# A change to a kernel

A Trainium2 kernel in raw Bass. Each change is traced through the code before it is run; then its result is given, and at the end why.

## The inputs

From the reference program:

~~~python
kernel_name = 'mk_perceiver_d1_seqx_r2_6fbb17'
~~~

The reference program's inputs, by name, type and shape:

~~~text
x: float32 [4, 128, 512]
ctx_1024: float32 [4, 2048, 512]
L0_xattn_w_proj: float32 [512, 512]
L0_xattn_b_proj: float32 [512]
L0_attn_norm_w: float32 [512]
L0_attn_W_in: float32 [512, 192]
L0_attn_b_in: float32 [192]
L0_attn_W_x: float32 [64, 64]
L0_attn_b_x: float32 [64]
L0_attn_W_dt: float32 [64, 64]
L0_attn_b_dt: float32 [64]
L0_attn_W_out: float32 [64, 512]
L0_attn_b_out: float32 [512]
L0_ffn_gate_w: float32 [8, 512]
L0_ffn_gate_bias: float32 [8]
L0_ffn_w1: float32 [8, 512, 512]
L0_ffn_w3: float32 [8, 512, 512]
L0_ffn_w2: float32 [8, 512, 512]
L0_ffn_sw1: float32 [1024, 512]
L0_ffn_sw3: float32 [1024, 512]
L0_ffn_sw2: float32 [512, 1024]
~~~

## The kernel

This version passes the check below. Parts that the changes do not touch are left out, as marked.

~~~python
import concourse.bass as bass
from concourse import mybir
import numpy as np
F32 = mybir.dt.float32
I32 = mybir.dt.int32
F16 = mybir.dt.float16
U32 = mybir.dt.uint32
ALU = mybir.AluOpType
ACT = mybir.ActivationFunctionType
AX = mybir.AxisListType
P = 128
B = 4
D = 512
C = D // P
S = 2048
J = S // P
HD = 32
HG = P // HD
G = B * C
T = B * P
ST = 64
E = 8
K_TOP = 2
HS = J // 2
MB = HG * HG
KS = 3 * HD
KM = KS + 2
SC = float(HD) ** -0.5
EPS = 1e-5
WS = 16.0
NB = K_TOP * T // P + E - 1
NV = NB - E
STAGES = ([("shared", 0, it) for it in range(C)] + [("shared", 1, 0)] + [("block", k, 0) for k in range(NB)]
          + [("shared", 1, it) for it in range(1, C)])
FRONT = C + 1
STAGE_OF = {(kind, a, it): n for n, (kind, a, it) in enumerate(STAGES)}
def stage_of_block(k):
    return STAGE_OF["block", k, 0]
def seq_of_block(k):
    return 1 if k == 0 else k + 2
def seq_of_stage(n):
    kind, a, _ = STAGES[n]
    return seq_of_block(a) if kind == "block" else 2 * a
def home_of(q):
    return {0: 0, 1: 1, 2: 2}.get(q, (q - 1) % 2)
def splits_at(n):
    kind, k, it = STAGES[n]
    if kind == "shared":
        return {1: [(1, 0)], 2: [(1, 1), (2, 0)], 3: [(2, 1), (1, 2), (2, 2)], 4: [(3, 0), (3, 1)]}.get(n, [])
    return ([(seq_of_block(k + 1), m) for m in (1, 2) if 0 < k < NB - 1] + [(seq_of_block(1), 2)] * (k == 0)
            + [(seq_of_block(k + 2), 0) for _ in range(1) if k + 2 < NB])
def build_program(nc, t, out):
    sb = nc.alloc_sbuf_tensor
    scoped = []
    def temp(name, shape, dt):
        h = nc.sbuf_tensor(name, shape, dt)
        scoped.append(h)
        return h.__enter__()
# ... lines 59 to 72 left out
    eps = sb("eps", [P, 2], F32)
# ... lines 74 to 78 left out
    one = sb("one", [P, P], F32)
    trih = sb("trih", [P, 2, P], F16)
    idf = sb("idf", [P, P], F32)
    idh = sb("idh", [P, P], F16)
    wst = sb("wst", [P, 2, 3, C, D], F32)
    mv = sb("mv", [P, B, 2], F32)
    st6 = sb("st6", [P, B, 6], F32)
    lnv = sb("lnv", [P, 4, B], F32)
    gwh = sb("gwh", [P, C, 2 * E], F16)
    lgs = sb("lgs", [P, 6, B, E], F32)
    top = sb("top", [P, B, 8], F32)
    topi = sb("topi", [P, B, 8], U32)
    topf = sb("topf", [P, B, 8], F32)
    r1 = sb("r1", [P, 3, B], F32)
    oneh = sb("oneh", [P, K_TOP, B, E], F32)
    selh = sb("selh", [P, B, E], F16)
    rk = sb("rk", [P, 4, B, E], F32)
    ex = sb("ex", [P, 6, E], F32)
    exb = sb("exb", [P, NV, E], F32)
    exo = sb("exo", [P, NV], F32)
    exi = sb("exi", [P, NV], I32)
    posf = sb("posf", [P, K_TOP, B], F32)
    posu = sb("posu", [P, K_TOP, B], U32)
    gk = sb("gk", [P, K_TOP, B], F32)
    kt = temp("kt", [P, 2, HG, S // 4], F32)
    kh = temp("kh", [P, 2, HG, S // 4], F16)
    kl = temp("kl", [P, 2, HG, S // 4], F16)
    kstk = temp("kstk", [KM, 2, HG, S], F16)
    v = temp("v", [P, 2, J, P], F32)
    pt = temp("pt", [P, 4, 2, HG, P], F32)
    ps2 = temp("ps2", [P, 4, HG, P], F32)
    xs = temp("xs", [P, 2, HG, KM], F16)
    q1 = temp("q1", [KS, 2, HG, P], F16)
    q2 = temp("q2", [KM, 2, HG, P], F16)
    mx = temp("mx", [P, HG, HG], F32)
    negm = temp("negm", [P, HG, 2], F32)
    rden = temp("rden", [P, P], F32)
    ones = temp("ones", [P, HD], F32)
    for h in reversed(scoped):
        h.__exit__(None, None, None)
    scoped.clear()
    ws = temp("ws", [P, 3, 2, 3, C, D], F16)
    xh = temp("xh", [P, C, T], F16)
    xl = temp("xl", [P, C, T], F16)
    xt = temp("xt", [P, 2, 2 * C, P], F16)
    hf = temp("hf", [P, 2, T], F32)
    hh = temp("hh", [P, 2, T], F16)
    hl = temp("hl", [P, 2, T], F16)
    x1 = temp("x1", [P, B, D], F32)
    x2 = temp("x2", [P, B, D], F32)
# ... lines 129 to 140 left out
    hsn = temp("scan_h", [P, T], F32)
    yst = temp("scan_y", [P, T], F16)
    wo = temp("scan_wo", [P, 2, D], F16)
    for h in reversed(scoped):
        h.__exit__(None, None, None)
    scoped.clear()
    xs_rows = nc.dram_tensor("xs_rows", (NB * P, 2 * D), F16, kind="Internal").ap()
    ys_rows = nc.dram_tensor("ys_rows", (NB * P, D), F32, kind="Internal").ap()
    xg, ye = x[:, 0:3, :].bitcast(F16), xn[:, 0:2, :]
    sil = win[:, :, :].rearrange("p (h c) n -> p h (c n)", h=2)
    bank = nc.alloc_psum_tensor("bank", [P, 8, 512], F32)
    def half_bank(n):
        return bank[:, n, :].bitcast(F16)
    sem = nc.alloc_semaphore
    consts = sem("consts_loaded")
    x_in = sem("x_loaded")
    x0_in = sem("x_first_batch_loaded")
    id_in = sem("identity_and_ones_loaded")
    kt_in = [sem("kt_loaded_0"), sem("kt_loaded_1")]
    v_in = [sem("v_loaded_0"), sem("v_loaded_1")]
    k_rep = [[sem(f"k_stacked_{q}_{h}") for h in range(2)] for q in range(2)]
    split_hi = sem("split_hi")
    split_lo = sem("split_lo")
    lo_dve = sem("split_lo_by_vector")
    ones_set = sem("ones_set")
    zero_set = sem("zero_set")
    chain = sem("vector_chain")
    ln1_var = sem("ln1_var")
    roots = sem("roots")
    xn_done = sem("xn_done")
    xb_done = sem("x_plus_b_proj")
    win_done = sem("win_scaled")
    xs_hi = sem("queries_high")
# ... lines 174 to 177 left out
    q2_done = sem("shifted_copied")
    m_ready = sem("max_ring_filled")
    m_taken = sem("max_ring_taken")
    mx_step = sem("max_step")
    st_done = sem("scores_ready")
    exp_done = sem("exp_done")
    add_done = sem("pair_sums_ready")
# ... lines 185 to 217 left out
    w_in = [[sem(f"w{m}_loaded_{q}") for m in range(3)] for q in range(2)]
# ... lines 219 to 234 left out
    yg_in = [sem(f"expert_rows_gathered_{b}") for b in range(B)]
    eps_set = sem("eps_set")
    wo_hi = sem("w_out_high")
    wo_lo = sem("w_out_low")
    w_hi = [sem(f"w{m}_hi") for m in range(3)]
    w_lo = [sem(f"w{m}_lo") for m in range(3)]
    a_ready = sem("up_gate_ready")
    b_ready = sem("up_value_ready")
    sil_done = sem("silu_done")
    mul_done = sem("mul_done")
    h_hi = sem("h_hi")
    h_lo = sem("h_lo")
    down_done = sem("down_done")
    y_ready = sem("mixture_ready")
    x3_done = sem("x3_done")
    stored = sem("stored")
    MAXIMA = (range(4, 8), range(8, 13), range(13, MB), range(0, 4))
    def block_of(k):
        h, k = divmod(k, 2 * HG)
        return k // 2, 2 * h + k % 2
    def queries_of(j):
        q = xn[:, :, :].rearrange("p b (c n) -> p (b c) n", c=C)[:, j, :].rearrange("p (a d) -> p a d", a=HG)
        return q, xs[:, j % 2, :, :]
    def maxima_in(i, p):
        j = i + 1 + p // 3
        return [(j, k) for k in MAXIMA[p] if j < G]
    def scores_in(i, p):
        return [n for n in (HS * i + 2 * p + 2, HS * i + 2 * p + 3) if n < HS * G]
    CONSTS = [(wproj[:, :, :], "wproj"), (win[:, :, :], "win"), (normw[:, :], "normw"), (bproj[:, :], "bproj"),
              (bout[:, :], "bout"), (wx[:, :], "wx"), (wout[:, :], "wout"), (cols[:, :], "cols"),
              (gwt[:, :, :], "gwt"), (gbias[:, :, :], "gbias"), (iota[:, :], "iota"), (idf[:, :], "idf")]
    block = nc.Block()
    blk = block.__enter__()
    @blk.sync
    def _(sp):
        def load_k(j):
            if j >= 2:
                sp.wait_ge(split_lo, j - 1)
            sp.dma_start(kt[:, j % 2, :, :], t["keysT"][j]).then_inc(kt_in[j % 2], 16)
        def load_v(j):
            if j >= 2:
                sp.wait_ge(pv_done, HS * (j - 1))
            sp.dma_start(v[:, j % 2, :, :], t["vals"][j]).then_inc(v_in[j % 2], 16)
        def copies(j, h, src, rows):
            for row in rows:
                for q in (2 * h, 2 * h + 1):
                    sp.dma_start(kstk[row:row + HD, j % 2, :, q * S // 4:(q + 1) * S // 4],
                                 src[q * HD:(q + 1) * HD, j % 2, :, :]).then_inc(k_rep[j % 2][h], 16)
        def stack(j, h):
            sp.wait_ge(split_lo, j + 1)
            if j >= 2:
                sp.wait_ge(st_done, HS * (j - 2) + HS // 2 * (h + 1))
            copies(j, h, kh, (0, 2 * HD))
            copies(j, h, kl, (HD,))
        sp.dma_start(x[:, 0, :], t["x"][:, 0, :]).then_inc(x0_in, 16)
        load_k(0)
        sp.dma_start(idh[:, :], t["idh"]).then_inc(id_in, 16)
        sp.dma_start(kstk[KS:KM, :, :, :], t["ones"]).then_inc(id_in, 16)
        sp.dma_start(x[:, 1:B, :], t["x"][:, 1:B, :]).then_inc(x_in, 16)
        load_k(1)
        sp.wait_ge(split_hi, 2)
        copies(0, 0, kh, (0, 2 * HD))
        sp.wait_ge(lo_dve, 1)
        sp.wait_ge(split_lo, 1)
        copies(0, 0, kl, (HD,))
        stack(0, 1)
        stack(1, 0)
        load_k(2)
        load_v(0)
        stack(1, 1)
        load_k(3)
        for i in range(G):
            if i + 4 < G:
                load_k(i + 4)
            if i + 1 < G:
                load_v(i + 1)
            if i + 2 < G:
                stack(i + 2, 0)
                stack(i + 2, 1)
            if i == G - 3:
                for dst, name in CONSTS:
                    sp.dma_start(dst, t[name]).then_inc(consts, 16)
            if i == G - 2:
                for u in range(2):
                    for m in range(3):
                        sp.dma_start(wst[:, u, m, :, :], t["ffw"][2 * u, m]).then_inc(w_in[u][m], 16)
        sp.wait_ge(zero_set, 1)
        for k in range(NB):
            sp.dma_start(xs_rows[k * P:(k + 1) * P, :], zero[:, :].bitcast(F16)).then_inc(xs_zero, 16)
        def load_w(q, m, expert):
            sp.wait_ge(w_lo[m], q - 1)
            sp.dma_start(wst[:, q % 2, m, :, :], t["ffw"][expert, m]).then_inc(w_in[q % 2][m], 16)
        for m in range(3):
            load_w(2, m, 1)
        sp.wait_ge(xs_in, 16 * K_TOP * B)
        for m in range(3):
            load_w(3, m, 3)
        for k, m in ((2, 0), (2, 2), (2, 1), (3, 0), (3, 1), (3, 2), (4, 0)):
            load_w(seq_of_block(k), m, 2 + k)
        sp.wait_ge(ove_ready, 1)
        over = [sp.value_load(exi[0:1, j:j + 1], min_val=0, max_val=E - 1) for j in range(NV)]
        def expert_of(k):
            return 2 + k if k < E else over[k - E] + 2
        for k in range(4, NB):
            load_w(seq_of_block(k), 1, expert_of(k))
            load_w(seq_of_block(k), 2, expert_of(k))
            if k + 1 < NB:
                load_w(seq_of_block(k + 1), 0, expert_of(k + 1))
        for b in range(B):
            sp.wait_ge(x3_done, b + 1)
            sp.dma_start(out[b], x1[:, b, :]).then_inc(stored, 16)
        sp.wait_ge(stored, 16 * B)
    NC = 16 * len(CONSTS)
    @blk.scalar
    def _(act):
        def split_keys(j, h):
            heads = slice(h * HG // 2, (h + 1) * HG // 2)
            if h == 0:
                act.wait_ge(kt_in[j % 2], 16 * (j // 2 + 1))
                if j >= 2:
                    for half in range(2):
                        act.wait_ge(k_rep[j % 2][half], 16 * 6 * (j // 2))
            act.activation(kh[:, j % 2, heads, :].rearrange("p a s -> p (a s)"),
                           kt[:, j % 2, heads, :].rearrange("p a s -> p (a s)"), ACT.Copy).then_inc(split_hi, 1)
        def root(ready, count, b0, b1):
            act.wait_ge(ready, count)
            act.activation(lnv[:, 0, b0:b1], mv[:, b0:b1, 1], ACT.Sqrt, bias=eps[:, 0:1]).then_inc(roots, 1)
        def take_queries(j):
            act.wait_ge(qT_ready, j + 1)
            if j >= 2:
                act.wait_ge(m_ready, MB * (j - 1))
            act.activation(q1[:, j % 2, :, :], half_bank(6 + (j + 1) % 2)[0:KS, 512:1024]
                           .rearrange("k (a t) -> k a t", a=HG), ACT.Copy).then_inc(q1_done, 1)
        def take_shifted(j):
            act.wait_ge(sh_ready, j + 1)
            if j >= 2:
                act.wait_ge(st_done, HS * (j - 1))
            act.activation(q2[:, j % 2, :, :], half_bank(6 + j % 2)[0:KM, 512:1024]
                           .rearrange("k (a t) -> k a t", a=HG), ACT.Copy).then_inc(q2_done, 1)
        def queries_high(j):
            q, z = queries_of(j)
            act.wait_ge(xn_done, j // C + 1)
            if j >= 2:
                act.wait_ge(sh_ready, j - 1)
            act.activation(z[:, :, 0:2 * HD].rearrange("p a (r d) -> p a r d", r=2),
                           q.unsqueeze(2).broadcast_to([P, HG, 2, HD]), ACT.Copy).then_inc(xs_hi, 1)
        def exponent(n):
            act.wait_ge(st_done, n + 1)
            if n >= 4:
                act.wait_ge(pv_done, n - 3)
                act.wait_ge(add_done, n - 3)
            act.activation(pt[:, n % 4, :, :, :].rearrange("p j a t -> p (j a t)"),
                           bank[:, 2 * (n % 2):2 * (n % 2) + 2, :].rearrange("p j n -> p (j n)"),
                           ACT.Exp, scale=SC).then_inc(exp_done, 1)
        for h in range(2):
            split_keys(0, h)
        act.wait_ge(eps_set, 2)
        root(ln1_var, 1, 0, 1)
        queries_high(0)
        queries_high(1)
        for h in range(2):
            split_keys(1, h)
        root(ln1_var, B, 1, B)
        take_queries(0)
        take_queries(1)
        for h in range(2):
            split_keys(2, h)
        take_shifted(0)
        exponent(0)
        exponent(1)
        queries_high(2)
        for i in range(G):
            for p in range(HS // 2):
                for n in scores_in(i, p):
                    exponent(n)
                if p == 1 and i + 2 < G:
                    take_queries(i + 2)
                if p < 2 and i + 3 < G:
                    split_keys(i + 3, p)
                if p == 2 and i + 1 < G:
                    take_shifted(i + 1)
                if p == 3 and i + 3 < G:
                    queries_high(i + 3)
        def split_first(m):
            act.wait_ge(w_in[0][m], 16)
            act.activation(ws[:, 0, 0, m, :, :].rearrange("p c n -> p (c n)"),
                           wst[:, 0, m, :, :].rearrange("p c n -> p (c n)"), ACT.Copy, scale=WS).then_inc(w_hi[m], 1)
        def split_high(q, m):
            act.wait_ge(w_in[q % 2][m], 16 * (q // 2 + 1))
            if q >= 3:
                before = C - 1 if q == 3 else stage_of_block(q - 4)
                act.wait_ge((a_ready, b_ready, down_done)[m], before + 1)
            act.activation(ws[:, home_of(q), 0, m, :, :].rearrange("p c n -> p (c n)"),
                           wst[:, q % 2, m, :, :].rearrange("p c n -> p (c n)"), ACT.Copy, scale=WS)\
                .then_inc(w_hi[m], 1)
        def copy_high(b):
            act.wait_ge(h3T_ready, b + 1)
            act.activation(xh[:, :, b * P:(b + 1) * P], bank[:, b, :].rearrange("p (c n) -> p c n", c=C),
                           ACT.Copy).then_inc(xh_done, 1)
        def copy_normed(b):
            act.wait_ge(hnT_ready, b + 1)
            act.activation(hnT[:, :, b * P:(b + 1) * P], bank[:, 4 + b, :].rearrange("p (c n) -> p c n", c=C),
                           ACT.Copy).then_inc(hnT_act, 1)
        for b in range(B):
            root(ln2_var, b + 1, b, b + 1)
# ... lines 440 to 446 left out
        act.wait_ge(consts, NC)
        act.activation(wo[:, 0, :], wout[:, :], ACT.Copy, scale=WS).then_inc(wo_hi, 1)
        copy_normed(B - 1)
        split_first(1)
# ... lines 451 to 464 left out
        for b in range(B):
            act.activation(xr[:, b, 0:D], xn[:, b, :], ACT.Copy).then_inc(xr_hi, 1)
        act.wait_ge(log_sub, 1)
        act.activation(lgs[:, 1, :, :], lgs[:, 0, :, :], ACT.Exp).then_inc(log_exp, 1)
        def silu(n):
            act.wait_ge(a_ready, n + 1)
            if n >= 2:
                act.wait_ge(mul_done, n - 1)
            act.activation(sil[:, n % 2, :], bank[:, 6 if n == 1 else 4, :], ACT.Silu, scale=1.0 / WS)\
                .then_inc(sil_done, 1)
        def hidden_high(n):
            act.wait_ge(mul_done, n + 1)
            if n >= 2:
                act.wait_ge(down_done, n - 1)
            act.activation(hh[:, n % 2, :], hf[:, n % 2, :], ACT.Copy).then_inc(h_hi, 1)
        def copy_out(k):
            act.wait_ge(down_done, stage_of_block(k) + 1)
            if k >= 2:
                act.wait_ge(y_st[k % 2], 16 * (k // 2))
            act.activation(ye[:, k % 2, :], bank[:, 7, :], ACT.Copy, scale=1.0 / WS).then_inc(ye_done, 1)
        for n, (kind, k, it) in enumerate(STAGES):
            todo = splits_at(n)
            silu(n)
            for q, m in todo[:1]:
                split_high(q, m)
            hidden_high(n)
            if n > 0 and STAGES[n - 1][0] == "block":
                copy_out(STAGES[n - 1][1])
            for q, m in todo[1:]:
                split_high(q, m)
    @blk.gpsimd
    def _(pool):
        def split_keys(j, a):
            if a % 2 == 0:
                pool.wait_ge(split_hi, 2 * j + a // 2 + 1)
            low = pool.tensor_tensor(kl[:, j % 2, a, :], kt[:, j % 2, a, :], kh[:, j % 2, a, :], ALU.subtract)
            if a == HG - 1:
                low.then_inc(split_lo, 1)
        pool.memset(ones[:, :], 1.0).then_inc(ones_set, 1)
        pool.memset(one[:, :], 1.0).then_inc(one_set, 1)
        pool.memset(trih[:, 1, :], 1.0).then_inc(one_set, 1)
        pool.memset(eps[:, 0:1], EPS).then_inc(eps_set, 1)
        pool.memset(eps[:, 1:2], EPS * 1e-8).then_inc(eps_set, 1)
        def queries_low(j):
            q, z = queries_of(j)
            pool.wait_ge(xs_hi, j + 1)
            pool.tensor_tensor(z[:, :, 2 * HD:KS], q, z[:, :, 0:HD], ALU.subtract).then_inc(xs_lo, 1)
        for a in range(2, HG):
            split_keys(0, a)
        queries_low(0)
        queries_low(1)
        for j in range(1, 3):
            for a in range(HG):
                split_keys(j, a)
        queries_low(2)
        def pair_sum(n):
            pool.wait_ge(exp_done, n + 1)
            if n >= 4:
                pool.wait_ge(den_done, n - 3)
            pool.tensor_tensor(ps2[:, n % 4, :, :], pt[:, n % 4, 0, :, :], pt[:, n % 4, 1, :, :], ALU.add)\
                .then_inc(add_done, 1)
        def add_bias():
            pool.wait_ge(xn_done, B)
            pool.wait_ge(consts, NC)
            for b in range(B):
                pool.tensor_tensor(x[:, b, :], x[:, b, :], bproj[:, :], ALU.add).then_inc(xb_done, 1)
        for i in range(G):
            for hs in range(HS):
                pair_sum(HS * i + hs)
                if hs in (3, 5) and i + 3 < G:
                    for a in range(hs - 3, hs - 1):
                        split_keys(i + 3, a)
                if hs == HS - 1 and i + 3 < G:
                    queries_low(i + 3)
        add_bias()
# ... lines 540 to 548 left out
        for b in range(B):
            pool.wait_ge(xr_hi, b + 1)
            pool.tensor_tensor(xr[:, b, D:2 * D], xn[:, b, :], xr[:, b, 0:D], ALU.subtract).then_inc(xr_lo, 1)
        def load_x(k):
            if k >= 3:
                pool.wait_ge(xt_ready, k - 2)
            pool.dma_start(xg[:, k % 3, :], xs_rows[k * P:(k + 1) * P, :]).then_inc(xg_in[k % 3], 16)
        def store_y(k):
            pool.wait_ge(ye_done, k + 1)
            pool.dma_start(ys_rows[k * P:(k + 1) * P, :], ye[:, k % 2, :]).then_inc(y_st[k % 2], 16)
# ... lines 559 to 581 left out
    def _(dve):
        links = [0]
        def link(ins):
            links[0] += 1
            ins.then_inc(chain, 1)
            dve.wait_ge(chain, links[0])
        def stats(src, b, done):
            link(dve.bn_stats(st6[:, b, :], src[:, b, :]))
            dve.bn_aggr(mv[:, b, :], st6[:, b, :]).then_inc(done, 1)
        def take_max(j, k):
            a, q = block_of(k)
            dve.wait_ge(m_ready, MB * j + k + 1)
            dve.tensor_reduce(mx[:, a, q:q + 1], bank[:, 4 + k % 2, :], AX.X, ALU.max).then_inc(m_taken, 1)
        def shift(j):
            dve.wait_ge(m_taken, MB * (j + 1))
            z = xs[:, j % 2, :, :]
            dve.tensor_reduce(z[:, :, KS:KS + 1], mx[:, :, :], AX.X, ALU.max, negate=True).then_inc(mx_step, 1)
            dve.tensor_reduce(negm[:, :, 0:1], mx[:, :, :], AX.X, ALU.max, negate=True).then_inc(mx_step, 1)
            dve.wait_ge(mx_step, 4 * j + 1)
            dve.tensor_reduce(negm[:, :, 1:2], z[:, :, KS:KS + 1], AX.X, ALU.max, negate=True).then_inc(mx_step, 1)
            dve.wait_ge(mx_step, 4 * j + 3)
            with nc.allow_low_precision(reason="the sum of two terms is exact and rounded once"):
                dve.tensor_reduce(z[:, :, KS + 1:KM], negm[:, :, :], AX.X, ALU.add).then_inc(mx_step, 1)
        def invert(i):
            dve.wait_ge(den_done, HS * (i + 1))
            if i > 0:
                dve.wait_ge(o_free, i)
            dve.reciprocal(rden[:, :], bank[:, 6 + i % 2, P:2 * P]).then_inc(o_rd, 1)
        def divide(i):
            dve.wait_ge(o_rd, i + 1)
            dve.tensor_tensor(ao[:, i, :], bank[:, 6 + i % 2, 0:P], rden[:, :], ALU.mult).then_inc(o_free, 1)
        def first_norm(b0, b1):
            for b in range(b0, b1):
                stats(x, b, ln1_var)
        def first_normed(b0, b1):
            link(dve.reciprocal(lnv[:, 2, b0:b1], lnv[:, 0, b0:b1]))
            for b in range(b0, b1):
                dve.tensor_scalar(xn[:, b, :], x[:, b, :], mv[:, b, 0:1], lnv[:, 2, b:b + 1], ALU.subtract,
                                  ALU.mult).then_inc(xn_done, 1)
        dve.wait_ge(x0_in, 16)
        first_norm(0, 1)
        dve.wait_ge(split_hi, 1)
        dve.tensor_tensor(kl[:, 0, 0:2, :], kt[:, 0, 0:2, :], kh[:, 0, 0:2, :], ALU.subtract).then_inc(lo_dve, 1)
        dve.wait_ge(roots, 1)
        first_normed(0, 1)
        dve.wait_ge(xn_done, 1)
        dve.wait_ge(x_in, 16)
        first_norm(1, B)
        for k in range(MB):
            take_max(0, k)
        shift(0)
        for j, k in maxima_in(-1, 3):
            take_max(j, k)
        dve.wait_ge(roots, 2)
        first_normed(1, B)
        dve.wait_ge(xn_done, B)
        def scale_win():
            dve.wait_ge(consts, NC)
            for c in range(C):
                dve.tensor_scalar(win[:, c, :], win[:, c, :], normw[:, c:c + 1], None, ALU.mult)\
                    .then_inc(win_done, 1)
        for i in range(G):
            if i == G - 1:
                scale_win()
            for p in range(HS // 2):
                for j, k in maxima_in(i, p):
                    take_max(j, k)
                if p == 0 and i > 0:
                    invert(i - 1)
                    divide(i - 1)
                if p == 2 and i + 1 < G:
                    shift(i + 1)
        invert(G - 1)
        divide(G - 1)
        def split_low(q, m):
            dve.wait_ge(w_hi[m], q + 1)
            dve.scalar_tensor_tensor(ws[:, home_of(q), 1, m, :, :].rearrange("p c n -> p (c n)"),
                                     wst[:, q % 2, m, :, :].rearrange("p c n -> p (c n)"), WS,
                                     ws[:, home_of(q), 0, m, :, :].rearrange("p c n -> p (c n)"),
                                     ALU.mult, ALU.subtract).then_inc(w_lo[m], 1)
        dve.wait_ge(xb_done, B)
        for b in range(B):
# ... lines 664 to 675 left out
        link(dve.tensor_tensor_scan(upper[:, :], one[:, :], idf[:, :], 0.0, ALU.mult, ALU.add))
        dve.tensor_tensor(trih[:, 0, :], upper[:, :], idf[:, :], ALU.subtract).then_inc(tri_done, 1)
        dve.wait_ge(wo_hi, 1)
        dve.scalar_tensor_tensor(wo[:, 1, :], wout[:, :], WS, wo[:, 0, :], ALU.mult, ALU.subtract).then_inc(wo_lo, 1)
        link(dve.tensor_copy(gwh[:, :, 0:E], gwt[:, :, :]))
        dve.tensor_tensor(gwh[:, :, E:2 * E], gwt[:, :, :], gwh[:, :, 0:E], ALU.subtract).then_inc(gw_split, 1)
        split_low(0, 0)
        split_low(0, 1)
# ... lines 684 to 698 left out
        def third_norm(b):
            dve.wait_ge(roots, 11 + b)
            link(dve.reciprocal(lnv[:, 2, b:b + 1], lnv[:, 0, b:b + 1]))
            dve.tensor_scalar(xn[:, b, :], x2[:, b, :], mv[:, b, 0:1], lnv[:, 2, b:b + 1], ALU.subtract,
                              ALU.mult).then_inc(h3_done, 1)
        def split_tokens(b):
            dve.wait_ge(xh_done, b + 1)
            dve.tensor_tensor(xl[:, :, b * P:(b + 1) * P], bank[:, b, :].rearrange("p (c n) -> p c n", c=C),
                              xh[:, :, b * P:(b + 1) * P], ALU.subtract).then_inc(xl_done, 1)
        for b in range(B):
            dve.wait_ge(scan_out, b + 1)
# ... lines 710 to 724 left out
        def over_e(col):
            return r1[:, col, :].unsqueeze(2).broadcast_to([P, B, E])
        link(dve.tensor_reduce(r1[:, 0, :], lg, AX.X, ALU.max))
        dve.tensor_tensor(lgs[:, 0, :, :], lg, over_e(0), ALU.subtract).then_inc(log_sub, 1)
        def choose_experts():
            dve.wait_ge(log_exp, 1)
# ... lines 731 to 743 left out
        def place_tokens():
            ranks = bank[:, 1, 0:B * E].rearrange("p (b e) -> p b e", b=B)
            total = bank[:, 1, B * E:(B + 1) * E]
            limits, order = starts[:, 1:4], iota[:, 0:NV]
            def per_token(row):
                return row.unsqueeze(1).broadcast_to([P, B, E])
            dve.wait_ge(rank_ready, 1)
# ... lines 751 to 774 left out
        def gated(n):
            dve.wait_ge(sil_done, n + 1)
            dve.wait_ge(b_ready, n + 1)
            dve.scalar_tensor_tensor(hf[:, n % 2, :], bank[:, 7 if n == 1 else 5, :], 1.0 / WS, sil[:, n % 2, :],
                                     ALU.mult, ALU.mult).then_inc(mul_done, 1)
        def hidden_low(n):
            dve.wait_ge(h_hi, n + 1)
            dve.tensor_tensor(hl[:, n % 2, :], hf[:, n % 2, :], hh[:, n % 2, :], ALU.subtract).then_inc(h_lo, 1)
        def slots(k):
            dve.wait_ge(xt_ready, k + 1)
            if k >= 2:
                dve.wait_ge(b_ready, stage_of_block(k - 2) + 1)
            dve.tensor_copy(xt[:, k % 2, :, :], half_bank(6).rearrange("p (c n) -> p c n", c=2 * C)).then_inc(xt_done, 1)
        choose_experts()
        def combine(b):
            dve.wait_ge(yg_in[b], 16 * K_TOP)
            link(dve.scalar_tensor_tensor(x2[:, b, :], yg[:, K_TOP * b, :], gk[:, 0, b:b + 1], x2[:, b, :], ALU.mult,
                                          ALU.add))
            link(dve.scalar_tensor_tensor(x2[:, b, :], yg[:, K_TOP * b + 1, :], gk[:, 1, b:b + 1], x2[:, b, :],
                                          ALU.mult, ALU.add))
        def finish(b):
            dve.wait_ge(y_ready, b + 1)
            dve.scalar_tensor_tensor(x1[:, b, :], bank[:, b, :], 1.0 / WS, x2[:, b, :], ALU.mult, ALU.add)\
                .then_inc(x3_done, 1)
        for n, (kind, k, it) in enumerate(STAGES):
# ... lines 800 to 811 left out
            if n == FRONT - 1:
                slots(0)
                slots(1)
            if kind == "block" and k + 2 < NB:
                slots(k + 2)
            for q, m in todo[1:]:
# ... lines 818 to 823 left out
    def _(pe):
        def queries(j):
            pe.wait_ge(xs_lo, j + 1)
            if j >= 3:
                pe.wait_ge(o_free, j - 2)
            for a in range(HG):
                mm = pe.transpose(half_bank(6 + (j + 1) % 2)[0:KS, 512 + a * P:512 + (a + 1) * P],
                                  xs[:, j % 2, a, 0:KS], idh[:, :])
            mm.then_inc(qT_ready, 1)
        def max_scores(j, k):
            a, q = block_of(k)
            if k == 0:
                pe.wait_ge(q1_done, j + 1)
            if k % (2 * HG) == 0:
                pe.wait_ge(k_rep[j % 2][k // (2 * HG)], 16 * 6 * (j // 2 + 1))
            if j > 0 or k >= 2:
                pe.wait_ge(m_taken, MB * j + k - 1)
            pe.matmul(bank[:, 4 + k % 2, :], q1[:, j % 2, a, :], kstk[0:KS, j % 2, a, q * 512:(q + 1) * 512],
                      start=True, stop=True).then_inc(m_ready, 1)
        def shifted(j):
            pe.wait_ge(mx_step, 4 * j + 4)
            pe.wait_ge(q1_done, min(j + 2, G))
            for a in range(HG):
                mm = pe.transpose(half_bank(6 + j % 2)[0:KM, 512 + a * P:512 + (a + 1) * P], xs[:, j % 2, a, :],
                                  idh[:, :])
            mm.then_inc(sh_ready, 1)
        def scores(n):
            i, hs = divmod(n, HS)
            if hs == 0:
                pe.wait_ge(q2_done, i + 1)
            if n >= 2:
                pe.wait_ge(exp_done, n - 1)
            for j in range(2):
                tile = 2 * hs + j
                for a in range(HG):
                    mm = pe.matmul(bank[:, 2 * (n % 2) + j, a * P:(a + 1) * P],
                                   kstk[:, i % 2, a, tile * P:(tile + 1) * P], q2[:, i % 2, a, :],
                                   start=True, stop=True)
            mm.then_inc(st_done, 1)
        def values(n):
            i, hs = divmod(n, HS)
            pe.wait_ge(exp_done, n + 1)
            if hs == 0:
                pe.wait_ge(v_in[i % 2], 16 * (i // 2 + 1))
                if i >= 2:
                    pe.wait_ge(o_free, i - 1)
            for j in range(2):
                tile = 2 * hs + j
                for a in range(HG):
                    mm = pe.matmul(bank[a * HD:(a + 1) * HD, 6 + i % 2, 0:P], v[:, i % 2, tile, a * HD:(a + 1) * HD],
                                   pt[:, n % 4, j, a, :], start=(tile == 0), stop=(tile == J - 1),
                                   skip_group_check=True)
            mm.then_inc(pv_done, 1)
        def denominators(n):
            i, hs = divmod(n, HS)
            pe.wait_ge(add_done, n + 1)
            for a in range(HG):
                mm = pe.matmul(bank[a * HD:(a + 1) * HD, 6 + i % 2, P:2 * P], ones[:, :], ps2[:, n % 4, a, :],
                               start=False, stop=(hs == HS - 1), skip_group_check=True)
            mm.then_inc(den_done, 1)
        pe.wait_ge(ones_set, 1)
        pe.wait_ge(id_in, 32)
        queries(0)
        queries(1)
        for k in range(MB):
            max_scores(0, k)
        shifted(0)
        def first_products(i, p):
            tenants = maxima_in(i, p)
            for j, k in tenants[0:2]:
                max_scores(j, k)
            for a, n in enumerate(scores_in(i, p)):
                scores(n)
                if p == 1 and a == 0 and i + 2 < G:
                    queries(i + 2)
                for j, k in tenants[2 + a:3 + a]:
                    max_scores(j, k)
            for j, k in tenants[4:]:
                max_scores(j, k)
        def second_products(i, p):
            done = [HS * i + 2 * p, HS * i + 2 * p + 1]
            for n in (done[0] - 2, done[1] - 2):
                if n >= 0:
                    denominators(n)
            for n in done:
                values(n)
        first_products(-1, 3)
        for i in range(G):
            for p in range(3):
                first_products(i, p)
                second_products(i, p)
            if i + 1 < G:
                shifted(i + 1)
            tenants = maxima_in(i, 3)
            for j, k in tenants[0:2]:
                max_scores(j, k)
            second_products(i, 3)
            for a, n in enumerate(scores_in(i, 3)):
                scores(n)
                for j, k in tenants[2 + a:3 + a]:
                    max_scores(j, k)
        denominators(HS * G - 2)
        denominators(HS * G - 1)
        pe.wait_ge(consts, NC)
        pe.wait_ge(exp_done, HS * G)
        def project(b):
            pe.wait_ge(o_free, C * (b + 1))
            for c in range(C):
                mm = pe.matmul(bank[:, b, :], ao[:, C * b + c, :], wproj[:, c, :], start=(c == 0), stop=(c == C - 1))
            mm.then_inc(proj_done, 1)
        def transpose_normed(b):
            pe.wait_ge(hn_done, b + 1)
            for c in range(C):
                mm = pe.transpose(bank[:, 4 + b, c * P:(c + 1) * P], hn[:, b, c * P:(c + 1) * P], idf[:, :])
            mm.then_inc(hnT_ready, 1)
        def scan_in(b0, b1, n, columns, ready):
            pe.wait_ge(hnT_act, b1)
            part = slice(b0 * P, b1 * P)
            for c in range(C):
                mm = pe.matmul(bank[:, n, part], win[:, c, columns], hnT[:, c, part], start=(c == 0),
                               stop=(c == C - 1))
            mm.then_inc(ready, 1)
        UZ, GG = slice(0, 2 * ST), slice(2 * ST, 4 * ST)
# ... lines 947 to 967 left out
        for b in range(B):
# ... lines 969 to 971 left out
            mm.then_inc(scan_out, 1)
        def up(n, it, tokens=slice(0, T), last=True):
            part = slice(it * P, (it + 1) * P)
            home = home_of(seq_of_stage(n))
# ... lines 976 to 999 left out
        def transpose_slots(k):
            pe.wait_ge(xg_in[k % 3], 16 * (k // 3 + 1))
            pe.wait_ge(xt_done, k) if k else pe.wait_ge(mul_done, 2)
            for c in range(2 * C):
                mm = pe.transpose(half_bank(6)[:, c * P:(c + 1) * P], xg[:, k % 3, c * P:(c + 1) * P], idh[:, :])
            mm.then_inc(xt_ready, 1)
        def transpose_tokens(b):
            pe.wait_ge(h3_done, b + 1)
            for c in range(C):
                mm = pe.transpose(bank[:, b, c * P:(c + 1) * P], xn[:, b, c * P:(c + 1) * P], idf[:, :])
            mm.then_inc(h3T_ready, 1)
        FIRST, SECOND = slice(0, T // 2), slice(T // 2, T)
# ... lines 1012 to 1044 left out
        def down(n):
# ... lines 1046 to 1049 left out
            if kind == "shared":
# ... lines 1051 to 1062 left out
                return
            pe.wait_ge(ye_done, k) if k else pe.wait_ge(mul_done, 2)
            for it in range(C):
                part = slice(it * P, (it + 1) * P)
# ... lines 1067 to 1072 left out
        for n, (kind, k, it) in enumerate(STAGES):
            if n < 2:
                continue
            pe.wait_ge(mul_done, n if n > 2 else 1)
            if kind == "shared":
                up(n, it)
# ... lines 1079 to 1092 left out
def kernel(**inputs):
# ... lines 1094 to 1096 left out
    ctx = a["ctx_1024"]
    def rows(w):
        w = w.reshape(*w.shape[:-2], w.shape[-2] // P, P, w.shape[-1])
        return np.moveaxis(w, -2, -3)
    def spread(row):
        return np.broadcast_to(row, (P, *row.shape))
    w1 = np.concatenate([a["ffn_sw1"].reshape(2, D, D), a["ffn_w1"]])
    w3 = np.concatenate([a["ffn_sw3"].reshape(2, D, D), a["ffn_w3"]])
    w2 = np.concatenate([a["ffn_sw2"].reshape(D, 2, D).transpose(1, 0, 2), a["ffn_w2"]])
    ffw = np.stack([rows(w.transpose(0, 2, 1)) for w in (w1, w3, w2)], axis=1)
    cols = np.zeros((P, 4), np.float32)
    cols[:, 0] = a["attn_b_in"][:P]
    for n, part in enumerate((a["attn_b_in"][P:], a["attn_b_x"], a["attn_b_dt"])):
        cols[:, n + 1] = np.concatenate([part, part])
    w_in = a["attn_W_in"]
# ... lines 1112 to 1134 left out
    for name, arr in arrays.items():
        arr = np.ascontiguousarray(arr)
        feed[f"in_{name}"] = arr
        aps[name] = nc.dram_tensor(f"in_{name}", arr.shape, mybir.dt.from_np(arr.dtype), kind="ExternalInput").ap()
    out = nc.dram_tensor("out_0", (B, P, D), F32, kind="ExternalOutput").ap()
# ... lines 1140 to 1143 left out
~~~

## The check

Each version is built for the chip and then run in the instruction-level simulator with its race detector on. The run must end, and the outputs must be finite and agree with the reference within bounds. A version can fail by a data race, a semaphore race, a deadlock, NaN or inf, wrong values, a read of memory that it has not written, or a refusal by the build. The simulator fills memory that was never written with NaN and refuses most reads of bytes that still belong to an earlier tile.

## Change 1, to the kernel above

~~~diff
--- before.py
+++ after.py
@@ -100,10 +100,12 @@
     posf = sb("posf", [P, K_TOP, B], F32)
     posu = sb("posu", [P, K_TOP, B], U32)
     gk = sb("gk", [P, K_TOP, B], F32)
-    kt = temp("kt", [P, 2, HG, S // 4], F32)
-    kh = temp("kh", [P, 2, HG, S // 4], F16)
-    kl = temp("kl", [P, 2, HG, S // 4], F16)
+    kt = temp("kt", [P, 2, S], F32)
+    kh = temp("kh", [P, 2, S], F16)
+    kl = temp("kl", [P, 2, S], F16)
     kstk = temp("kstk", [KM, 2, HG, S], F16)
+    third = wst[0:KM, 1, :, :, :].rearrange("p m c n -> p (m c n)").bitcast(F16)[:, 0:HG * S]
+    stacks = [kstk[:, 0, :, :], kstk[:, 1, :, :], third.rearrange("p (a s) -> p a s", a=HG)]
     v = temp("v", [P, 2, J, P], F32)
     pt = temp("pt", [P, 4, 2, HG, P], F32)
     ps2 = temp("ps2", [P, 4, HG, P], F32)
@@ -155,10 +157,11 @@
     consts = sem("consts_loaded")
     x_in = sem("x_loaded")
     x0_in = sem("x_first_batch_loaded")
-    id_in = sem("identity_and_ones_loaded")
+    id_in = sem("identity_loaded")
+    ones_in = sem("ones_rows_loaded")
     kt_in = [sem("kt_loaded_0"), sem("kt_loaded_1")]
     v_in = [sem("v_loaded_0"), sem("v_loaded_1")]
-    k_rep = [[sem(f"k_stacked_{q}_{h}") for h in range(2)] for q in range(2)]
+    k_rep = [[sem(f"k_stacked_{q}_{a}") for a in range(HG)] for q in range(3)]
     split_hi = sem("split_hi")
     split_lo = sem("split_lo")
     lo_dve = sem("split_lo_by_vector")
@@ -250,8 +253,7 @@
     stored = sem("stored")
     MAXIMA = (range(4, 8), range(8, 13), range(13, MB), range(0, 4))
     def block_of(k):
-        h, k = divmod(k, 2 * HG)
-        return k // 2, 2 * h + k % 2
+        return divmod(k, S // 512)
     def queries_of(j):
         q = xn[:, :, :].rearrange("p b (c n) -> p (b c) n", c=C)[:, j, :].rearrange("p (a d) -> p a d", a=HG)
         return q, xs[:, j % 2, :, :]
@@ -270,54 +272,63 @@
         def load_k(j):
             if j >= 2:
                 sp.wait_ge(split_lo, j - 1)
-            sp.dma_start(kt[:, j % 2, :, :], t["keysT"][j]).then_inc(kt_in[j % 2], 16)
+            for a in range(HG):
+                sp.dma_start(kt[a * HD:(a + 1) * HD, j % 2, :].rearrange("d (q s) -> d q s", q=4),
+                             t["keysT"][j, :, a, :].rearrange("(q d) s -> d q s", q=4)).then_inc(kt_in[j % 2], 16)
         def load_v(j):
             if j >= 2:
                 sp.wait_ge(pv_done, HS * (j - 1))
             sp.dma_start(v[:, j % 2, :, :], t["vals"][j]).then_inc(v_in[j % 2], 16)
-        def copies(j, h, src, rows):
-            for row in rows:
-                for q in (2 * h, 2 * h + 1):
-                    sp.dma_start(kstk[row:row + HD, j % 2, :, q * S // 4:(q + 1) * S // 4],
-                                 src[q * HD:(q + 1) * HD, j % 2, :, :]).then_inc(k_rep[j % 2][h], 16)
-        def stack(j, h):
+        def copy(j, a, src, row):
+            sp.dma_start(stacks[j % 3][row:row + HD, a, :], src[a * HD:(a + 1) * HD, j % 2, :])\
+                .then_inc(k_rep[j % 3][a], 16)
+        def stack(j):
             sp.wait_ge(split_lo, j + 1)
-            if j >= 2:
-                sp.wait_ge(st_done, HS * (j - 2) + HS // 2 * (h + 1))
-            copies(j, h, kh, (0, 2 * HD))
-            copies(j, h, kl, (HD,))
+            if j >= 3:
+                sp.wait_ge(st_done, HS * (j - 2))
+            for a in range(HG):
+                copy(j, a, kh, 0)
+                copy(j, a, kh, 2 * HD)
+                copy(j, a, kl, HD)
         sp.dma_start(x[:, 0, :], t["x"][:, 0, :]).then_inc(x0_in, 16)
         load_k(0)
         sp.dma_start(idh[:, :], t["idh"]).then_inc(id_in, 16)
-        sp.dma_start(kstk[KS:KM, :, :, :], t["ones"]).then_inc(id_in, 16)
+        sp.wait_ge(kt_in[0], 16 * HG)
         sp.dma_start(x[:, 1:B, :], t["x"][:, 1:B, :]).then_inc(x_in, 16)
+        sp.wait_ge(split_hi, 2)
+        copy(0, 0, kh, 0)
+        copy(0, 0, kh, 2 * HD)
+        sp.wait_ge(lo_dve, 2)
+        sp.wait_ge(split_lo, 1)
+        copy(0, 0, kl, HD)
         load_k(1)
-        sp.wait_ge(split_hi, 2)
-        copies(0, 0, kh, (0, 2 * HD))
-        sp.wait_ge(lo_dve, 1)
-        sp.wait_ge(split_lo, 1)
-        copies(0, 0, kl, (HD,))
-        stack(0, 1)
-        stack(1, 0)
+        for a in range(1, HG):
+            copy(0, a, kh, 0)
+            copy(0, a, kh, 2 * HD)
+            copy(0, a, kl, HD)
+        sp.dma_start(kstk[KS:KM, :, :, :], t["ones"]).then_inc(ones_in, 16)
+        sp.dma_start(stacks[2][KS:KM, :, :], t["ones"][:, 0, :, :]).then_inc(ones_in, 16)
         load_k(2)
         load_v(0)
-        stack(1, 1)
+        stack(1)
         load_k(3)
+        stack(2)
         for i in range(G):
             if i + 4 < G:
                 load_k(i + 4)
             if i + 1 < G:
                 load_v(i + 1)
-            if i + 2 < G:
-                stack(i + 2, 0)
-                stack(i + 2, 1)
+            if i + 3 < G:
+                stack(i + 3)
             if i == G - 3:
                 for dst, name in CONSTS:
                     sp.dma_start(dst, t[name]).then_inc(consts, 16)
             if i == G - 2:
-                for u in range(2):
-                    for m in range(3):
-                        sp.dma_start(wst[:, u, m, :, :], t["ffw"][2 * u, m]).then_inc(w_in[u][m], 16)
+                for m in range(3):
+                    sp.dma_start(wst[:, 0, m, :, :], t["ffw"][0, m]).then_inc(w_in[0][m], 16)
+        sp.wait_ge(st_done, HS * (G - 1))
+        for m in range(3):
+            sp.dma_start(wst[:, 1, m, :, :], t["ffw"][2, m]).then_inc(w_in[1][m], 16)
         sp.wait_ge(zero_set, 1)
         for k in range(NB):
             sp.dma_start(xs_rows[k * P:(k + 1) * P, :], zero[:, :].bitcast(F16)).then_inc(xs_zero, 16)
@@ -348,14 +359,13 @@
     @blk.scalar
     def _(act):
         def split_keys(j, h):
-            heads = slice(h * HG // 2, (h + 1) * HG // 2)
+            part = slice(h * S // 2, (h + 1) * S // 2)
             if h == 0:
-                act.wait_ge(kt_in[j % 2], 16 * (j // 2 + 1))
+                act.wait_ge(kt_in[j % 2], 16 * HG * (j // 2 + 1))
                 if j >= 2:
-                    for half in range(2):
-                        act.wait_ge(k_rep[j % 2][half], 16 * 6 * (j // 2))
-            act.activation(kh[:, j % 2, heads, :].rearrange("p a s -> p (a s)"),
-                           kt[:, j % 2, heads, :].rearrange("p a s -> p (a s)"), ACT.Copy).then_inc(split_hi, 1)
+                    for a in range(HG):
+                        act.wait_ge(k_rep[(j - 2) % 3][a], 16 * 3 * ((j - 2) // 3 + 1))
+            act.activation(kh[:, j % 2, part], kt[:, j % 2, part], ACT.Copy).then_inc(split_hi, 1)
         def root(ready, count, b0, b1):
             act.wait_ge(ready, count)
             act.activation(lnv[:, 0, b0:b1], mv[:, b0:b1, 1], ACT.Sqrt, bias=eps[:, 0:1]).then_inc(roots, 1)
@@ -386,19 +396,20 @@
             act.activation(pt[:, n % 4, :, :, :].rearrange("p j a t -> p (j a t)"),
                            bank[:, 2 * (n % 2):2 * (n % 2) + 2, :].rearrange("p j n -> p (j n)"),
                            ACT.Exp, scale=SC).then_inc(exp_done, 1)
+        act.wait_ge(eps_set, 2)
+        act.activation(r1[:, 0, 0:2], eps[:, :], ACT.Sqrt)
         for h in range(2):
             split_keys(0, h)
-        act.wait_ge(eps_set, 2)
         root(ln1_var, 1, 0, 1)
         queries_high(0)
         queries_high(1)
-        for h in range(2):
-            split_keys(1, h)
-        root(ln1_var, B, 1, B)
         take_queries(0)
         take_queries(1)
-        for h in range(2):
-            split_keys(2, h)
+        root(ln1_var, B, 1, B)
+        act.activation(r1[:, 1, 0:2], eps[:, :], ACT.Exp)
+        for j in range(1, 3):
+            for h in range(2):
+                split_keys(j, h)
         take_shifted(0)
         exponent(0)
         exponent(1)
@@ -494,28 +505,28 @@
                 split_high(q, m)
     @blk.gpsimd
     def _(pool):
-        def split_keys(j, a):
-            if a % 2 == 0:
-                pool.wait_ge(split_hi, 2 * j + a // 2 + 1)
-            low = pool.tensor_tensor(kl[:, j % 2, a, :], kt[:, j % 2, a, :], kh[:, j % 2, a, :], ALU.subtract)
-            if a == HG - 1:
+        def split_keys(j, c):
+            part = slice(c * 512, (c + 1) * 512)
+            if c % 2 == 0 or j == 0:
+                pool.wait_ge(split_hi, 2 * j + c // 2 + 1)
+            low = pool.tensor_tensor(kl[:, j % 2, part], kt[:, j % 2, part], kh[:, j % 2, part], ALU.subtract)
+            if c == 3:
                 low.then_inc(split_lo, 1)
+        pool.memset(eps[:, 0:1], EPS).then_inc(eps_set, 1)
+        pool.memset(eps[:, 1:2], EPS * 1e-8).then_inc(eps_set, 1)
         pool.memset(ones[:, :], 1.0).then_inc(ones_set, 1)
         pool.memset(one[:, :], 1.0).then_inc(one_set, 1)
         pool.memset(trih[:, 1, :], 1.0).then_inc(one_set, 1)
-        pool.memset(eps[:, 0:1], EPS).then_inc(eps_set, 1)
-        pool.memset(eps[:, 1:2], EPS * 1e-8).then_inc(eps_set, 1)
         def queries_low(j):
             q, z = queries_of(j)
             pool.wait_ge(xs_hi, j + 1)
             pool.tensor_tensor(z[:, :, 2 * HD:KS], q, z[:, :, 0:HD], ALU.subtract).then_inc(xs_lo, 1)
-        for a in range(2, HG):
-            split_keys(0, a)
+        split_keys(0, 3)
         queries_low(0)
         queries_low(1)
         for j in range(1, 3):
-            for a in range(HG):
-                split_keys(j, a)
+            for c in range(4):
+                split_keys(j, c)
         queries_low(2)
         def pair_sum(n):
             pool.wait_ge(exp_done, n + 1)
@@ -620,15 +631,19 @@
                                   ALU.mult).then_inc(xn_done, 1)
         dve.wait_ge(x0_in, 16)
         first_norm(0, 1)
-        dve.wait_ge(split_hi, 1)
-        dve.tensor_tensor(kl[:, 0, 0:2, :], kt[:, 0, 0:2, :], kh[:, 0, 0:2, :], ALU.subtract).then_inc(lo_dve, 1)
+        for h, part in ((0, slice(0, 1024)), (1, slice(1024, 1536))):
+            dve.wait_ge(split_hi, h + 1)
+            dve.tensor_tensor(kl[:, 0, part], kt[:, 0, part], kh[:, 0, part], ALU.subtract).then_inc(lo_dve, 1)
         dve.wait_ge(roots, 1)
         first_normed(0, 1)
         dve.wait_ge(xn_done, 1)
         dve.wait_ge(x_in, 16)
         first_norm(1, B)
-        for k in range(MB):
-            take_max(0, k)
+        for k in range(0, MB, 2):
+            a, q = block_of(k)
+            dve.wait_ge(m_ready, k + 2)
+            pair = 2 * (k // 2 % 3)
+            dve.tensor_reduce(mx[:, a, q:q + 2], bank[:, pair:pair + 2, :], AX.X, ALU.max).then_inc(m_taken, 2)
         shift(0)
         for j, k in maxima_in(-1, 3):
             take_max(j, k)
@@ -834,11 +849,14 @@
             a, q = block_of(k)
             if k == 0:
                 pe.wait_ge(q1_done, j + 1)
-            if k % (2 * HG) == 0:
-                pe.wait_ge(k_rep[j % 2][k // (2 * HG)], 16 * 6 * (j // 2 + 1))
-            if j > 0 or k >= 2:
+            if q == 0:
+                pe.wait_ge(k_rep[j % 3][a], 16 * 3 * (j // 3 + 1))
+            if j > 0:
                 pe.wait_ge(m_taken, MB * j + k - 1)
-            pe.matmul(bank[:, 4 + k % 2, :], q1[:, j % 2, a, :], kstk[0:KS, j % 2, a, q * 512:(q + 1) * 512],
+            elif k >= 6 and k % 2 == 0:
+                pe.wait_ge(m_taken, k - 4)
+            home = 4 + k % 2 if j > 0 else k % 6
+            pe.matmul(bank[:, home, :], q1[:, j % 2, a, :], stacks[j % 3][0:KS, a, q * 512:(q + 1) * 512],
                       start=True, stop=True).then_inc(m_ready, 1)
         def shifted(j):
             pe.wait_ge(mx_step, 4 * j + 4)
@@ -857,7 +875,7 @@
                 tile = 2 * hs + j
                 for a in range(HG):
                     mm = pe.matmul(bank[:, 2 * (n % 2) + j, a * P:(a + 1) * P],
-                                   kstk[:, i % 2, a, tile * P:(tile + 1) * P], q2[:, i % 2, a, :],
+                                   stacks[i % 3][:, a, tile * P:(tile + 1) * P], q2[:, i % 2, a, :],
                                    start=True, stop=True)
             mm.then_inc(st_done, 1)
         def values(n):
@@ -882,7 +900,7 @@
                                start=False, stop=(hs == HS - 1), skip_group_check=True)
             mm.then_inc(den_done, 1)
         pe.wait_ge(ones_set, 1)
-        pe.wait_ge(id_in, 32)
+        pe.wait_ge(id_in, 16)
         queries(0)
         queries(1)
         for k in range(MB):
@@ -907,7 +925,11 @@
                     denominators(n)
             for n in done:
                 values(n)
-        first_products(-1, 3)
+        pe.wait_ge(ones_in, 32)
+        scores(0)
+        scores(1)
+        for j, k in maxima_in(-1, 3):
+            max_scores(j, k)
         for i in range(G):
             for p in range(3):
                 first_products(i, p)
~~~

### Trace

1. The hunks in diff order.
   - kt, kh, kl become [P, 2, S]. `third` is an F16 view of `wst[0:KM, 1]`, and `stacks` holds three key stacks.
   - `id_in` loses the ones rows to `ones_in`. `k_rep` becomes 3 x HG.
   - `block_of` becomes `divmod(k, 4)`.
   - SP: load_k issues four DMAs, one per head. `copy` and `stack` go per head, the prologue is reordered, stack runs three ahead, and the wst[1] load moves behind a st_done wait.
   - ACT: column halves, k_rep waits per head, two dummy activations into r1, take_queries moved earlier.
   - Pool: column quarters, eps memsets first, only quarter 3 of group 0.
   - DVE: two lo_dve parts, paired maxima over banks 0 to 5.
   - PE: max banks k % 6 for j = 0, stacks, `id_in` 16, ones_in 32, scores(0) and scores(1) before the maxima of group 1.

2. Shapes and layout. `wst[0:KM,1]` holds 3*4*512 = 6144 fp32 = 12288 F16 per partition, and `third` takes HG*S = 8192 of them. The SBUF total does not grow: kt is 2*2048 as before. The old layout put keysT row q*32+d, head a, column s at `kstk[row+d, a, q*512+s]`. The new load puts it at `kt[a*32+d, q*512+s]` through "(q d) s -> d q s", and `copy` moves 32 partitions to `stacks[..][row+d, a, :]`. The address is the same, and each DMA steps partitions in dim 0 only on the SBUF side.

3. kt_in counts. Four DMAs of 16 make 64 per group, and ACT waits `16 * HG * (j // 2 + 1)`: 64 for j = 0, 128 for j = 2, 512 for j = 14. Can group 2's DMAs fill group 0's wait? load_k(2) stands after `split_lo` 1, which follows both splits of group 0, so only full counts meet the waits. DVE also reads kt slot 0. SP waits `lo_dve` 2 before load_k(2), so that read is covered.

4. Group 0's low parts. DVE covers 0:1024 after split_hi 1 and 1024:1536 after split_hi 2. Pool covers 1536:2048: `c % 2 == 0 or j == 0` makes it wait split_hi 0+1+1 = 2. The whole row is written. SP waits lo_dve 2 and split_lo 1 before any copy from kl. Pool's reuse of kl slot 0 for j = 2 waits split_hi 5, which ACT raises only after `k_rep[0][a]` has reached 48 for all a, so the copies are done reading.

5. k_rep. Three copies per head give 48 per stack. PE waits `16 * 3 * (j // 3 + 1)` at q == 0: j = 0 needs 48 in slot 0, j = 3 needs 96, j = 15 needs 288. ACT for j waits on group j-2: j = 5 waits slot 0 at 96, which is stack 3. Could stack(j+1), in the same slot as j-2, satisfy that wait early? It needs split_lo j+2, which needs ACT's split j+1, issued after that wait. The race closes there.

6. Stack reuse. stack(3) rewrites slot 0 after `st_done` HS*1 = 8, when all scores of group 0 have completed. Its maxima precede those on PE, and matmuls complete in program order by the Trainium skill's page "TensorE: Matmul & The Clock Gate". stack(15) waits 104 and rewrites slot 0 of group 12. stack(14) fills `third` after 96, when group 11 is done.

7. `third` against the weight loads. At i = 14 SP writes only `wst[:, 0]`. `wst[:, 1]` is written after `st_done` HS*15 = 120, the end of group 14, its last user in `third` (14 % 3 = 2). Group 15 uses slot 0. load_w(3) still waits for w_lo. Closed.

8. Ones rows. Both DMAs add to ones_in, total 32. PE waits 32 before scores(0), the first read of rows 96:98. max_scores reads 0:KS only. Copies touch rows 0:96, so these rows stay. `t["ones"][:, 0, :, :]` is [2, HG, S] and fits.

9. PSUM for j = 0. PE k = 6 writes bank 0, held by k = 0; it waits m_taken 2, the first pair's increment. k = 14 writes bank 2, held by k = 8; it waits 10, the fifth pair. Odd k follows its even partner. DVE pair k = 6 reads banks 0 and 1 after m_ready 8: `2 * (3 % 3)` = 0. k = 10 gives 2*(5 % 3) = 4, matching 10 % 6. The output `mx[:, a, q:q + 2]` has q 0 or 2 and input [P, 2, 512] reduced on X, which is consistent.

10. Handing banks 0 to 5 on. scores(0) writes banks 0 and 1, last held by k = 12 and 13, with no exp_done wait for n < 2. `shifted(0)` before it waits mx_step 4, which DVE raises only after `m_taken` 16. The same covers banks 2 and 3. max_scores(1, 0) waits m_taken 15, met at 16, and bank 4's last tenant k = 10 is taken. max_scores(1, 2) waits 17, raised by take_max(1, 0). Counts rejoin the old sequence.

11. The increment itself: `.then_inc(m_taken, 2)` on a compute instruction. The Trainium skill's opening page, "Trainium Kernel Development and Optimization", lists among its constraints that compute semaphores go up by 1. Does that refuse the build? The printed code offers no other compute increment above 1, and the skill does not say that a builder check exists. `then_inc` takes a count. This remains a small open risk of refusal; arithmetically the waits are exact.

12. Prologue deadlock check. SP: x0, load_k(0), idh, wait kt_in[0] 64, x, wait split_hi 2 (ACT needs eps_set, now first on Pool), lo_dve 2 (DVE needs x0 and split_hi), split_lo 1. ACT: root 1, queries_high(0) and (1) on xn_done 1, take_queries on qT_ready 1 and 2. PE reaches queries(0) with ones_set and id_in 16, and xs_lo comes from Pool after split_keys(0, 3). ACT's root(ln1_var, B) needs x_in, already issued. split_keys(1) needs load_k(1), and split_keys(2) needs load_k(2) behind copies that wait on nothing later. stack(1) and stack(2) follow from split_lo 2 and 3. take_shifted(0) then releases scores(0). No cycle.

13. Steady state. At SP i = 0, stack(3) waits split_lo 4, from ACT's splits at i = 0, p = 0 and 1, and st_done 8, reached by PE at p = 2. PE first needs stack 3 at i = 1, p = 3. A middle trip, i = 6: stack(9) needs st_done 56 and is needed at i = 7, p = 3. load_v(8) after it needs pv_done 56, and values(64) comes at i = 8. No cycle; the last, stack(15) at i = 12, needs 104 and is needed at i = 13.

14. Dummy activations. They read eps after eps_set 2 and write `r1[:, 0, 0:2]` and `r1[:, 1, 0:2]`. ACT's queue is strict FIFO by the skill's ScalarE queue statement on the PSUM page, and later ACT increments such as `roots` precede DVE's r1 writes. roots is not raised by them, so waits 1 and 2 keep their meaning. The r1 values are overwritten by the tensor_reduce before the logits use them.

15. Remaining waits. The removed `first_products(-1, 3)` issued scores 0 and 1 and maxima 0 to 3 of group 1; all reappear. DVE's take order is still 0 to 3. CONSTS at i = 13 come after split_lo 16 and pv_done 104; their declarations lie partly in lines left out, so an alias is not claimed.

16. Weighing. No fault is established. The riskiest new access is `third` inside wst[1], closed by `sp.wait_ge(st_done, HS * (G - 1))`; the reuse of banks 0 to 3 is closed by mx_step 4. What remains is the increment of 2 and the larger semaphore count, neither shown to be refused. The expected result is a pass.

Verdict before the run: it passes the check (chance of passing: 83 in 100).

### Result

The version passed the check. It also gave the right result on a Trainium2 chip.

## Why change 1 passed

A near version failed with a semaphore race:

~~~text
SemaphoreRace: SP (I-79) increments semaphore 103:identity_and_ones_loaded from 16 to 32 and is not ordered after PE (I-3686)'s wait for it >= 16, which can be met by SP (I-57) (incremented it to 16) and also by this update: on hardware the wait may pass after either.
~~~

From that version to this one:

~~~diff
--- before.py
+++ after.py
@@ -158,5 +158,6 @@
     x_in = sem("x_loaded")
     x0_in = sem("x_first_batch_loaded")
-    id_in = sem("identity_and_ones_loaded")
+    id_in = sem("identity_loaded")
+    ones_in = sem("ones_rows_loaded")
     kt_in = [sem("kt_loaded_0"), sem("kt_loaded_1")]
     v_in = [sem("v_loaded_0"), sem("v_loaded_1")]
@@ -306,6 +307,6 @@
             copy(0, a, kh, 2 * HD)
             copy(0, a, kl, HD)
-        sp.dma_start(kstk[KS:KM, :, :, :], t["ones"]).then_inc(id_in, 16)
-        sp.dma_start(stacks[2][KS:KM, :, :], t["ones"][:, 0, :, :]).then_inc(id_in, 16)
+        sp.dma_start(kstk[KS:KM, :, :, :], t["ones"]).then_inc(ones_in, 16)
+        sp.dma_start(stacks[2][KS:KM, :, :], t["ones"][:, 0, :, :]).then_inc(ones_in, 16)
         load_k(2)
         load_v(0)
@@ -925,5 +926,5 @@
             for n in done:
                 values(n)
-        pe.wait_ge(id_in, 48)
+        pe.wait_ge(ones_in, 32)
         scores(0)
         scores(1)
~~~

The easiest place to break is the split of `id_in`. PE now starts before the ones rows are loaded, on `pe.wait_ge(id_in, 16)`, because `queries(0)` needs only the identity. The ones rows are loaded much later on SP, and `scores(0)` is the first to read rows KS:KM.

What keeps it right is the separate semaphore: `t["ones"]` increments `ones_in` twice, and PE waits `ones_in` for 32. So `id_in` has one increment of 16 and `ones_in` has two that are both required; no wait can be met by a different set of increments.

The near version put both ones DMAs on `id_in` and waited 48 before `scores(0)`. Its message names SP I-79, raising the semaphore from 16 to 32, as not ordered after PE I-3686's wait for 16, which SP I-57 was meant to meet. I-57 is likely the idh load and I-79 the first ones load. The rule behind the message: a wait must not be reachable through a later increment that is ordered neither after the wait nor after the increments that the wait counted. The skill's DMA page supplies the mechanism: a DMA runs on up to 16 engines that finish independently, and the semaphore counts them, so two DMAs in flight on one semaphore can mix.

A new memory reuse, `third` in `wst[0:KM, 1]`, is held by `sp.wait_ge(st_done, HS * (G - 1))`.

The trace in hindsight. The forecast was right. Steps 7, 8 and 10 closed the main memory risks; step 8 counted `ones_in` to 32 but did not ask whether PE's wait on `id_in` could be met by another DMA, the near version's fault.

In step 3, load_k(2) does stand behind both splits of group 0, and the wait for j = 14 is 64 * 8 = 512.

Step 14's claim that ACT increments precede DVE's r1 writes rested partly on left-out lines. Its claim that the tensor_reduce overwrites the r1 values can be seen in print for row 0 only: the printed tensor_reduce writes `r1[:, 0, :]`, and no printed line writes row 1 after the second dummy activation. The run settles step 11's doubt: an increment of 2 on `m_taken` was accepted, in the simulator and on the chip, though the skill's page gives 1 for compute semaphores.

To carry over. When a change delays one of several DMAs that share a semaphore and lowers an early wait to the first DMA's count, check that every later DMA on the semaphore is ordered after that wait or after the first DMA's increment.
